# A change to a kernel

A Trainium2 kernel in raw Bass. Each change is traced through the code before it is run; then its result is given, and at the end why.

## The inputs

The reference program's inputs, by name, type and shape:

~~~text
L0_attn_x: float32 [2, 1024, 128]
L0_attn_Wq: float32 [128, 128]
L0_attn_bq: float32 [128]
L0_attn_Wk: float32 [128, 1024]
L0_attn_bk: float32 [1024]
L0_attn_Wv: float32 [128, 1024]
L0_attn_bv: float32 [1024]
L0_attn_Wo: float32 [1024, 128]
L0_attn_bo: float32 [128]
L0_attn_Wc: float32 [8, 64]
L0_ffn_group_centroids: float32 [8, 128]
L0_ffn_expert_centroids: float32 [32, 128]
L0_ffn_bias: float32 [32]
L0_ffn_wg: float32 [32, 128, 256]
L0_ffn_wu: float32 [32, 128, 256]
L0_ffn_wd: float32 [32, 256, 128]
L0_ffn_sg: float32 [128, 256]
L0_ffn_su: float32 [128, 256]
L0_ffn_sd: float32 [256, 128]
~~~

## The kernel

This version passes the check below. Parts that the changes do not touch are left out, as marked.

~~~python
from contextlib import ExitStack
import concourse.bass as bass
from concourse import mybir
F32 = mybir.dt.float32
F32R = mybir.dt.float32r
BF16 = mybir.dt.bfloat16
U32 = mybir.dt.uint32
I32 = mybir.dt.int32
ALU = mybir.AluOpType
ACT = mybir.ActivationFunctionType
AX = mybir.AxisListType
P = 128
B, T, D = 2, 1024, 128
NT = B * T // P
HT = T // P
E, G, K = 32, 8, 4
EG = E // G
KG = G // 2
HID = 256
HC = HID // P
CAP = int(B * T / E * K * 1.25)
PAIR = 2 * CAP
PT = PAIR // P
NPAIR = E // 2
SLOTS = E * CAP
SKIP = 2 * SLOTS
NH, LAT, HD = 16, 64, 8
HG = 4
NG = NH // HG
RW = 32
R0 = 2
VW = LAT + 1
SCALE = 1.0 / 8.0
NEG = -1.0e30
C_ID, C_TRI, C_CS, C_CT, C_I8, C_I32 = 0, 128, 256, 384, 512, 520
C_SQ, C_LQ, C_SK, C_LK, C_S2, C_L2, C_EPS, C_ONE, C_N = 552, 553, 554, 555, 556, 557, 558, 560, 688
ROWS = [(i, c, min(512, (i + 1) * P) if c == 0 else (i - 3) * P) for i in range(HT) for c in range(1 + i // 4)]
NS = 2 * len(ROWS)
CHUNKS = [(j, j * P, 512 - j * P, 0) for j in range(4)] + \
         [(j, max(512, j * P), 1024 - max(512, j * P), 1) for j in range(8)]
NC = len(CHUNKS)
SLOT = HG * NC
def s_steps_at(n):
    return range(3 * (n - 4) // 4, 3 * (n - 3) // 4) if 4 <= n < 36 else range(0)
def program(nc, x, Wq, bq, WkT, bk, Wv, bv, Wo, bo, WcT, gcen, ecen, ebias, wg, wu, wd, sg, su, sd, consts, out):
    xbuf = nc.dram_tensor("xbuf", [SLOTS, D], F32).ap()
    ybuf = nc.dram_tensor("ybuf", [SLOTS, D], F32).ap()
    x_t = x.rearrange("b (n p) d -> p (b n) d", p=P)
    out_t = out.rearrange("b (n p) d -> p (b n) d", p=P)
    with ExitStack() as ctx:
        def sb(name, shape, dt=F32):
            return ctx.enter_context(nc.sbuf_tensor(name, shape, dt))
        def sem(name):
            return ctx.enter_context(nc.semaphore(name))
        PS = ctx.enter_context(nc.psum_tensor("PS", [P, 8, 512], F32))
        def flat(b0, n):
            return PS[:, b0:b0 + n, :].rearrange("p b n -> p (b n)")
# ... lines 58 to 65 left out
        xnT = sb("xnT", [P, NT * P])
        cen = sb("cen", [G + E, D])
        cenn = sb("cenn", [G + E, D])
        cenT = sb("cenT", [P, G + E])
# ... lines 70 to 78 left out
        rn = sb("rn", [P, HT])
        gs = sb("gs", [P, HT, G])
        es = sb("es", [P, HT, E])
# ... lines 82 to 102 left out
        yg = sb("yg", [P, HT, K, D])
# ... lines 104 to 126 left out
        M = sb("M", [P, HT, HG, RW])
        pT = sb("pT", [P, 4, 512])
        rec = sb("rec", [P, 2, 4, 1])
        area_o = sb("area_o", [P, HT * NH * LAT])
        area_v = sb("area_v", [P, HT * NH * VW + P - VW])
        def parts(area, first, *shapes):
            views, at = [], first
            for shape, pattern, sizes in shapes:
                v = area[:, at:at + shape]
                views.append(v.rearrange(pattern, **sizes) if pattern else v)
                at += shape
            assert at <= area.shape[1]
            return views
# ... lines 140 to 144 left out
        xeT0, xeT1 = parts(area_o, 4 * HC * 512, *[(PAIR, None, None)] * 2)
        xeT = [xeT0, xeT1]
        rows = (PAIR, "p (t d) -> p t d", dict(d=D))
        yo0, yo1, oh = parts(area_o, 4 * HC * 512 + 2 * PAIR, rows, rows, (HT * K * E, "p (n e) -> p n e", dict(e=E)))
        yo = [yo0, yo1]
        wkT, = parts(area_o, 0, (NH * LAT, None, None))
        wide = (2 * HID, "p (a n) -> p a n", dict(a=2))
        deep = (2 * HC * D, "p (a c n) -> p a c n", dict(a=2, c=HC))
        wgt0, wgt1, wut0, wut1, wdt0, wdt1, xe0, xe1, pc, geq = parts(
            area_v, 0, wide, wide, wide, wide, deep, deep, rows, rows,
            (HT * K * E, "p (n e) -> p n e", dict(e=E)), (HT * K * G, "p (n e) -> p n e", dict(e=G)))
        wgt, wut, wdt, xe = [wgt0, wgt1], [wut0, wut1], [wdt0, wdt1], [xe0, xe1]
        yT = parts(area_v, 0, (T, None, None), (T, None, None))
        s_const = sem("s_const")
        s_x = sem("s_x")
        s_cen = sem("s_cen")
# ... lines 161 to 164 left out
        s_dve = sem("s_dve")
# ... lines 166 to 176 left out
        xnT_ready = sem("xnT_ready")
        nrm_ready = sem("nrm_ready")
        sc_ready = sem("sc_ready")
        sel_ready = sem("sel_ready")
        gd_ready = sem("gd_ready")
        ge_ready = sem("ge_ready")
        cum_ready = sem("cum_ready")
        slot_ready = sem("slot_ready")
        scat = sem("scat")
# ... lines 186 to 208 left out
        qk_split = sem("qk_split")
# ... lines 210 to 214 left out
        qc_ready = sem("qc_ready")
        st_ready = sem("st_ready")
        exp_done = sem("exp_done")
        pv_done = sem("pv_done")
# ... lines 219 to 222 left out
        wo_ps = sem("wo_ps")
# ... lines 224 to 227 left out
        N_W = 13 * 16
# ... lines 229 to 322 left out
        def _(act):
            act.wait_ge(s_const, 16)
            act.wait_ge(s_cen, 48)
            nc.scalar.activation(cenn[:], cen[:], ACT.Square, accum_out=csq[:, 0:1]).then_inc(s_act, 1)
            act.wait_ge(s_act, 1)
            nc.scalar.activation(csq[:, 1:2], csq[:, 0:1], ACT.Sqrt).then_inc(s_cn, 1)
            def ln(r, H, norms):
                act.wait_ge(ln_stat, r + 1)
                nc.scalar.activation(std[:], mv[:, :, 1], ACT.Sqrt, bias=cst[:, C_EPS:C_EPS + 1]).then_inc(ln_std, 1)
                for q in range(2):
                    act.wait_ge(xnT_ps, 2 * r + q + 1)
                    nc.scalar.activation(xnT[:, H * T + 512 * q:H * T + 512 * q + 512], PS[:, q, :], ACT.Copy)\
                        .then_inc(xnT_ready, 1)
                if norms:
                    for t in range(HT):
                        act.wait_ge(xn_ready, HT * r + t + 1)
                        ins = nc.scalar.activation(sqj[:], xn[:, H * HT + t, :], ACT.Square,
                                                   accum_out=ssq[:, t:t + 1])
                        ins.then_inc(s_act, 1)
                        n_act[0] += 1
                        act.wait_ge(s_act, n_act[0])
                    nc.scalar.activation(nrm[:, H, :], ssq[:], ACT.Sqrt).then_inc(nrm_ready, 1)
            n_act = [1]
            def gates(f):
                act.wait_ge(gd_ready, f + 1)
                nc.scalar.activation(ge[:, f % 2], gd[:, f % 2], ACT.Exp).then_inc(ge_ready, 1)
            def shared(L):
                for q in range(4):
                    for c in range(HC):
                        n = 8 * L + 2 * q + c
                        act.wait_ge(sh_gu, n + 1)
                        if n >= 4:
                            act.wait_ge(sh_h, n - 3)
                        nc.scalar.activation(sil[q % 2][:, c, :], PS[:, 2 + c, :], ACT.Silu).then_inc(sh_sil, 1)
            def experts(L):
                with act.Fori(0, NPAIR // 2) as it:
                    for j in range(2):
                        act.wait_ge(xeT_ps, it * 2 + (NPAIR * L + j + 1))
                        nc.scalar.activation(xeT[j][:], flat(0, 2)[:, 0:PAIR], ACT.Copy).then_inc(xeT_sb, 1)
                        for a in range(2):
                            for c in range(HC):
                                act.wait_ge(gu_ready, it * 8 + (4 * NPAIR * L + 4 * j + 2 * a + c + 1))
                                act.wait_ge(h_ready, it * 8 + (4 * NPAIR * L + 4 * j + 2 * a + c + 1))
                                nc.scalar.activation(sil[a][:, c, 0:CAP], PS[:, 2 + c, 0:CAP], ACT.Silu)\
                                    .then_inc(sil_ready, 1)
            def qk_round(Gi):
                for q, col in ((0, C_SQ), (1, C_SK)):
                    act.wait_ge(qk_ps, 2 * Gi + q + 1)
                    if Gi and q == 0:
                        act.wait_ge(qc_ready, Gi)
                    if Gi and q == 1:
                        act.wait_ge(kz_ready, 16 * HG * Gi)
                    nc.scalar.activation((Qn, Kn)[q][:], flat(2 * q, 2), ACT.Identity,
                                         scale=cst[:, col:col + 1]).then_inc(tq_ready, 1)
            def attention(b):
                for j in range(HT):
                    act.wait_ge(v_ps, HT * b + j + 1)
                    nc.scalar.activation(vs[:, j, 0:8, 0:LAT], PS[:, 2 * (j % 2), :].rearrange("p (h l) -> p h l", l=LAT),
                                         ACT.Copy).then_inc(v_a, 1)
                qk_round(NG * b)
                for g in range(NG):
                    Gi = NG * b + g
                    for n in range(SLOT):
                        N = SLOT * Gi + n
                        if n == 1 and g + 1 < NG:
                            qk_round(Gi + 1)
                        w = CHUNKS[n % NC][2]
                        act.wait_ge(st_ready, N + 1)
                        if N >= 4:
                            act.wait_ge(pv_done, N - 3)
                        nc.scalar.activation(pT[:, N % 4, 0:w], PS[:, 4 + N % 2, 0:w], ACT.Exp).then_inc(exp_done, 1)
                for i in range(HT):
                    n = HT * b + i
                    act.wait_ge(yt_ps, n + 1)
                    if n >= 2:
                        act.wait_ge(wo_ps, n - 1)
                    nc.scalar.activation(yT[i % 2][:, 0:512], PS[:, 2 * (i % 2), :], ACT.Copy).then_inc(yt_a, 1)
            ln(0, 0, True)
            ln(1, 1, True)
            gates(0)
            gates(1)
            shared(0)
            experts(0)
            ln(2, 0, False)
            attention(0)
            ln(3, 0, True)
            gates(2)
            ln(4, 1, False)
            attention(1)
            ln(5, 1, True)
            gates(3)
            shared(1)
            experts(1)
        @block.vector
        def _(dve):
            n_dve = [0]
            def link(ins):
                n_dve[0] += 1
                ins.then_inc(s_dve, 1)
                dve.wait_ge(s_dve, n_dve[0])
# ... lines 423 to 466 left out
            def ln(r, H):
                t0 = H * HT
                for t in range(HT):
                    ins = nc.vector.bn_stats(st[:, t, :], xs[:, t0 + t, :])
                link(ins)
                for t in range(HT):
                    ins = nc.vector.bn_aggr(mv[:, t, :], st[:, t, :])
                ins.then_inc(ln_stat, 1)
                dve.wait_ge(ln_std, r + 1)
                link(nc.vector.reciprocal(rstd[:], std[:]))
                if r >= 2:
                    dve.wait_ge(scat, 32 * 16 * {2: 1, 3: 1, 4: 2, 5: 2}[r])
                for t in range(HT):
                    ts(xn[:, t0 + t, :], xs[:, t0 + t, :], mv[:, t, 0:1], rstd[:, t:t + 1], ALU.subtract, ALU.mult)\
                        .then_inc(xn_ready, 1)
            def route(f, H):
                dve.wait_ge(nrm_ready, f + 1)
                link(ts(rn[:], nrm[:, H, :], 1e-12, None, ALU.max))
                link(nc.vector.reciprocal(rn[:], rn[:]))
                dve.wait_ge(sc_ready, f + 1)
                sc = PS[:, 6, 0:HT * (G + E)].rearrange("p (t n) -> p t n", n=G + E)
                tt(gs[:], sc[:, :, 0:G], rn[:].unsqueeze(2).broadcast_to([P, HT, G]), ALU.mult)
                link(tt(es[:], sc[:, :, G:G + E], rn[:].unsqueeze(2).broadcast_to([P, HT, E]), ALU.mult))
                link(tt(es[:], es[:], ebb[:].unsqueeze(1).broadcast_to([P, HT, E]), ALU.add))
                for t in range(HT):
                    ins = nc.vector.max(v8[:, t, :], gs[:, t, :])
                link(ins)
                for t in range(HT):
                    ins = nc.vector.max_index(i8[:, t, :], v8[:, t, :], gs[:, t, :])
                link(ins)
                link(nc.vector.tensor_copy(idf[:], i8[:, :, 0:KG]))
                link(tt(geq[:], cst[:, C_I8:C_I8 + G].unsqueeze(1).broadcast_to([P, HT * KG, G]),
                        idf[:].rearrange("p t k -> p (t k)").unsqueeze(2).broadcast_to([P, HT * KG, G]), ALU.is_equal))
                link(nc.vector.tensor_reduce(gm[:], geq[:].rearrange("p (t k) g -> p t g k", k=KG), AX.X, ALU.add))
                ts(pen[:], gm[:], 1.0e9, -1.0e9, ALU.mult, ALU.add)
                gmf = gm[:].rearrange("p t g -> p (t g)").unsqueeze(2).broadcast_to([P, HT * G, EG])
                pnf = pen[:].rearrange("p t g -> p (t g)").unsqueeze(2).broadcast_to([P, HT * G, EG])
                mkf = mk[:].rearrange("p t (g e) -> p (t g) e", e=EG)
                link(tt(mkf, es[:].rearrange("p t (g e) -> p (t g) e", e=EG), gmf, ALU.mult))
                link(tt(mkf, mkf, pnf, ALU.add))
                for t in range(HT):
                    ins = nc.vector.max(v8[:, t, :], mk[:, t, :])
                link(ins)
                tt(gd[:, H], v8[:, :, 0:K], v8[:, :, 0:1].broadcast_to([P, HT, K]), ALU.subtract).then_inc(gd_ready, 1)
                for t in range(HT):
                    ins = nc.vector.max_index(i8[:, t, :], v8[:, t, :], mk[:, t, :])
                link(ins)
                link(nc.vector.tensor_copy(eif[:], i8[:, :, 0:K]))
                link(tt(oh[:], cst[:, C_I32:C_I32 + E].unsqueeze(1).broadcast_to([P, HT * K, E]),
                        eif[:].rearrange("p t k -> p (t k)").unsqueeze(2).broadcast_to([P, HT * K, E]), ALU.is_equal))
                with nc.allow_low_precision("zeros and ones"):
                    nc.vector.tensor_reduce(sel[:, H * HT:H * HT + HT, :], oh[:].rearrange("p (t k) e -> p t e k", k=K),
                                            AX.X, ALU.add).then_inc(sel_ready, 1)
                dve.wait_ge(ge_ready, f + 1)
                link(nc.vector.tensor_reduce(gsum[:], ge[:, H], AX.X, ALU.add))
                link(nc.vector.reciprocal(gsum[:], gsum[:]))
                tt(ge[:, H], ge[:, H], gsum[:].unsqueeze(2).broadcast_to([P, HT, K]), ALU.mult)
                dve.wait_ge(cum_ready, f + 1)
                cnt = PS[:, 7, H * HT * E:(H + 1) * HT * E].rearrange("p (t e) -> p t e", e=E)
                link(tt(pc[:].rearrange("p (t k) e -> p t k e", k=K), oh[:].rearrange("p (t k) e -> p t k e", k=K),
                        cnt.unsqueeze(2).broadcast_to([P, HT, K, E]), ALU.mult))
                link(nc.vector.tensor_reduce(pos[:], pc[:], AX.X, ALU.add))
                ts(over[:], pos[:], float(CAP), float(SKIP), ALU.is_gt, ALU.mult)
                ts(keep[:], pos[:], float(CAP), 0.5, ALU.is_le, ALU.mult)
                link(ts(pos[:], pos[:], float(CAP), -1.0, ALU.min, ALU.add))
                link(stt(slf[:], eif[:].rearrange("p t k -> p (t k)"), float(CAP), pos[:], ALU.mult, ALU.add))
                nc.vector.tensor_copy(gidx[:, H, :], slf[:])
                link(tt(gate[:, H, :], ge[:, H].rearrange("p t k -> p (t k)"), keep[:], ALU.mult))
                tt(sidx[:, H, :], slf[:], over[:], ALU.add).then_inc(slot_ready, 1)
            def shared(L):
                for q in range(4):
                    for c in range(HC):
                        n = 8 * L + 2 * q + c
                        dve.wait_ge(sh_sil, n + 1)
                        if n >= 4:
                            dve.wait_ge(sh_y, (n - 4) // 2 + 1)
                        tt(hb[q % 2][:, c, :], sil[q % 2][:, c, :], PS[:, 4 + c, :], ALU.mult).then_inc(sh_h, 1)
                    if q:
                        shared_x(L, q - 1)
                shared_x(L, 3)
# ... lines 547 to 550 left out
            def experts(L):
                with dve.Fori(0, NPAIR // 2) as it:
                    for j in range(2):
                        for a in range(2):
                            for c in range(HC):
                                dve.wait_ge(sil_ready, it * 8 + (4 * NPAIR * L + 4 * j + 2 * a + c + 1))
                                if c == 0:
                                    dve.wait_ge(y_ps, it * 4 + (2 * NPAIR * L + 2 * j + a) + 1)
                                tt(hb[a][:, c, 0:CAP], sil[a][:, c, 0:CAP], PS[:, 4 + c, 0:CAP], ALU.mult)\
                                    .then_inc(h_ready, 1)
                        dve.wait_ge(y_out[j], it * 16 + (16 * NPAIR // 2 * L + 16))
                        for a in range(2):
                            dve.wait_ge(y_ps, it * 4 + (2 * NPAIR * L + 2 * j + a + 3))
                            ya = PS[:, 6 + a, 0:3 * D].rearrange("p (t d) -> p t d", d=D)
                            if a == 0:
                                nc.vector.tensor_copy(yo[j][:, 0:2, :], ya[:, 0:2, :])
                                nc.vector.tensor_copy(yo[j][0:64, 2, :], ya[0:64, 2, :]).then_inc(y_sb, 1)
                            else:
                                nc.vector.tensor_copy(yo[j][64:P, 2, :], ya[64:P, 0, :])
                                nc.vector.tensor_copy(yo[j][:, 3:5, :], ya[:, 1:3, :]).then_inc(y_sb, 1)
            def combine(L, H):
                for t in range(HT):
                    dve.wait_ge(gath[t], 16 * K * (2 * L + H + 1))
                    xt = xs[:, H * HT + t, :]
                    for k in range(K):
                        ins = stt(xt, yg[:, t, k, :], gate[:, H, t * K + k:t * K + k + 1], xt, ALU.mult, ALU.add)
                        if k < K - 1:
                            link(ins)
                    ins.then_inc(comb, 1)
                dve.wait_ge(comb, HT * (2 * L + H + 1))
            def qk_parts(Gi):
                for q, (dst, col) in enumerate(((Qn, C_LQ), (Kn, C_LK))):
                    dve.wait_ge(tq_ready, 2 * Gi + q + 1)
                    stt(dst[:], flat(2 * q, 2), cst[:, col:col + 1], dst[:].bitcast(F32), ALU.mult, ALU.add)\
                        .then_inc(qk_split, 1)
            def row_max(Gi, s):
                i, c, w = ROWS[s // 2]
                hp = s % 2
                dve.wait_ge(s_ready, NS * Gi + s + 1)
                nc.vector.tensor_reduce(mxp[:, i, c, 2 * hp:2 * hp + 2], PS[:, 2 * hp:2 * hp + 2, 0:w], AX.X, ALU.max)\
                    .then_inc(smax, 1)
            def max_parts(Gi):
                dve.wait_ge(smax, NS * Gi + NS)
                link(tt(mxm[:], mxp[:, :, 0, :], mxp[:, :, 1, :], ALU.max))
                if Gi:
                    dve.wait_ge(mt_ready, Gi)
                link(ts(M[:, :, :, 0].bitcast(F32R), mxm[:], -1.0, None, ALU.mult))
                stt(M[:, :, :, 1].bitcast(F32R), mxm[:], -1.0, M[:, :, :, 0], ALU.mult, ALU.subtract)\
                    .then_inc(m_ready, 1)
            def q_with_max(Gi):
                dve.wait_ge(mt_ready, Gi + 1)
                tt(Qc[Gi % 2][:], flat(0, 2), Qn[:].bitcast(F32), ALU.add).then_inc(qc_ready, 1)
            def normalise(Gi, hh, half):
                X = HG * Gi + hh
                dve.wait_ge(pv_done, SLOT * Gi + NC * hh + (4 if half == 0 else NC))
                o = PS[:, 6 + half, :].rearrange("p (t l) -> p t l", l=P)
                link(nc.vector.reciprocal(rec[:, half], o[:, :, LAT:VW]))
                h = (Gi % NG) * HG + hh
                tt(os_[:, 4 * half:4 * half + 4, h * LAT:(h + 1) * LAT], o[:, :, 0:LAT],
                   rec[:, half].broadcast_to([P, 4, LAT]), ALU.mult).then_inc(norm_done, 1)
            def attention(b):
                nc.vector.memset(area_v[:, HT * NH * VW:], 0.0)
                nc.vector.memset(vs[:, :, :, LAT:VW], 1.0)
                for j in range(HT):
                    dve.wait_ge(v_ps, HT * b + j + 1)
                    nc.vector.tensor_copy(vs[:, j, 8:16, 0:LAT],
                                          PS[:, 2 * (j % 2) + 1, :].rearrange("p (h l) -> p h l", l=LAT)).then_inc(v_d, 1)
                qk_parts(NG * b)
                for s in range(NS):
                    row_max(NG * b, s)
                max_parts(NG * b)
                q_with_max(NG * b)
                for g in range(NG):
                    Gi = NG * b + g
                    for n in range(SLOT):
                        if n % NC == 6:
                            normalise(Gi, n // NC, 0)
                        if n % NC == 2 and n > NC:
                            normalise(Gi, n // NC - 1, 1)
                        if g + 1 < NG:
                            if n == 2:
                                qk_parts(Gi + 1)
                            for s in s_steps_at(n):
                                row_max(Gi + 1, s)
                            if n == 36:
                                max_parts(Gi + 1)
                            if n == 39:
                                q_with_max(Gi + 1)
                    normalise(Gi, HG - 1, 1)
                for i in range(HT):
                    n = HT * b + i
                    dve.wait_ge(yt_ps, n + 1)
                    if n >= 2:
                        dve.wait_ge(wo_ps, n - 1)
                    nc.vector.tensor_copy(yT[i % 2][:, 512:1024], PS[:, 2 * (i % 2) + 1, :]).then_inc(yt_d, 1)
                    if i:
                        add_x(b, i - 1)
                add_x(b, HT - 1)
                dve.wait_ge(wo_x, HT * (b + 1))
            def add_x(b, i):
                dve.wait_ge(wo_ps, HT * b + i + 1)
                xt = xs[:, HT * b + i, :]
                tt(xt, PS[:, 6 + i % 2, 0:D], xt, ALU.add).then_inc(wo_x, 1)
            dve.wait_ge(s_x, 64)
            ln(0, 0)
            ln(1, 1)
            route(0, 0)
            route(1, 1)
            fold()
            shared(0)
            experts(0)
            combine(0, 0)
            ln(2, 0)
            attention(0)
            combine(0, 1)
            ln(3, 0)
            route(2, 0)
            ln(4, 1)
            attention(1)
            ln(5, 1)
            route(3, 1)
            shared(1)
            experts(1)
            combine(1, 0)
            combine(1, 1)
        @block.tensor
        def _(pe):
            mm = nc.tensor.matmul
            def ln(r, H):
                for q in range(2):
                    for t in range(4):
                        tile = 4 * q + t
                        pe.wait_ge(xn_ready, HT * r + tile + 1)
                        ins = nc.tensor.transpose(PS[:, q, t * P:(t + 1) * P], xn[:, H * HT + tile, :], ident)
                    ins.then_inc(xnT_ps, 1)
            def scores(r, H):
                pe.wait_ge(xnT_ready, 2 * r + 2)
                for t in range(HT):
                    c0 = (H * HT + t) * P
                    ins = mm(PS[:, 6, t * (G + E):(t + 1) * (G + E)], xnT[:, c0:c0 + P], cenT[:], start=True, stop=True)
                ins.then_inc(sc_ready, 1)
            def counts(f, H):
                pe.wait_ge(sel_ready, f + 1)
                t0, t1 = H * HT, H * HT + HT
                def cols(a, b):
                    return PS[:, 7, a * E:b * E]
                for j in range(t1 - 1):
                    a = max(j + 1, t0)
                    mm(cols(a, t1).rearrange("p (t e) -> p t e", e=E), onesb[:],
                       sel[:, j:j + 1, :].broadcast_to([P, t1 - a, E]), start=(j == 0), stop=False, skip_group_check=True)
                mm(cols(t0, t1), trib[:], sel[:, t0:t1, :].rearrange("p t e -> p (t e)"), start=False, stop=True,
                   skip_group_check=True).then_inc(cum_ready, 1)
            def shared(L):
                def down(q):
                    pe.wait_ge(sh_h, 8 * L + 2 * q + 2)
                    if q >= 2:
                        pe.wait_ge(sh_x, 4 * L + q - 1)
                    for c in range(HC):
                        for t in range(4):
                            ins = mm(PS[:, 6 + q % 2, t * D:(t + 1) * D], hb[q % 2][:, c, t * P:(t + 1) * P], sdw[:, c, :],
                                     start=(c == 0 and t == 0), stop=(c == HC - 1), skip_group_check=True)
                    ins.then_inc(sh_y, 1)
                for q in range(4):
                    for c in range(HC):
                        n = 8 * L + 2 * q + c
                        if q:
                            pe.wait_ge(sh_h, n - 1)
                        rhs = xnT[:, 512 * q:512 * q + 512]
                        mm(PS[:, 2 + c, :], sgw[:, c * P:(c + 1) * P], rhs, start=True, stop=True)
                        mm(PS[:, 4 + c, :], suw[:, c * P:(c + 1) * P], rhs, start=True, stop=True).then_inc(sh_gu, 1)
                    if q:
                        down(q - 1)
                down(3)
            def experts(L):
                pe.wait_ge(sh_x, 4 * L + 4)
                with pe.Fori(0, NPAIR // 2) as it:
                    for j in range(2):
                        pe.wait_ge(x_in[j], it * 16 + (16 * NPAIR // 2 * L + 16))
                        for t in range(PT):
                            ins = nc.tensor.transpose(flat(0, 2)[:, t * P:(t + 1) * P], xe[j][:, t, :], ident)
                        ins.then_inc(xeT_ps, 1)
                        pe.wait_ge(w_in[j], it * 64 + (64 * NPAIR // 2 * L + 64))
                        pe.wait_ge(xeT_sb, it * 2 + (NPAIR * L + j + 1))
                        for a in range(2):
                            gate_up(L, it, j, a)
                            if a:
                                down(L, it, j, 0)
                        down(L, it, j, 1)
# ... lines 739 to 760 left out
            def values(b):
                for j in range(HT):
                    if j >= 2:
                        pe.wait_ge(v_a, HT * b + j - 1)
                        pe.wait_ge(v_d, HT * b + j - 1)
                    for c in range(2):
                        ins = mm(PS[:, 2 * (j % 2) + c, :], xnT[:, (HT * b + j) * P:(HT * b + j + 1) * P],
                                 wv_in[:, 512 * c:512 * c + 512], start=True, stop=True)
                    ins.then_inc(v_ps, 1)
                pe.wait_ge(v_a, HT * (b + 1))
                pe.wait_ge(v_d, HT * (b + 1))
            def qk(Gi):
                b, g = Gi // NG, Gi % NG
                if Gi % NG:
                    pe.wait_ge(qc_ready, Gi)
                gc = slice(g * HG * RW, (g + 1) * HG * RW)
                for q, (w, bias) in enumerate(((wqx, bqx), (wkx, bkx))):
                    for c in range(2):
                        o = PS[:, 2 * q + c, :]
                        mm(o, w[:].rearrange("p h r -> p (h r)")[:, gc], xnT[:, b * T + 512 * c:b * T + 512 * c + 512],
                           start=True, stop=False)
                        ins = mm(o, bias[:, gc], ones2[:], start=False, stop=True)
                    ins.then_inc(qk_ps, 1)
            def s_rows(Gi, s):
                i, c, w = ROWS[s // 2]
                hp = s % 2
                if s == 0:
                    pe.wait_ge(qk_split, 2 * Gi + 2)
                    pe.wait_ge(kz_ready, 16 * HG * (Gi + 1))
                if s >= 2:
                    pe.wait_ge(smax, NS * Gi + s - 1)
                diag = c == i // 4
                for hh in range(2):
                    o = PS[:, 2 * hp + hh, 0:w]
                    ins = mm(o, Qn[:, i * P:(i + 1) * P], Kz[Gi % 2][:, 2 * hp + hh, 512 * c:512 * c + w],
                             start=True, stop=not diag)
                    if diag:
                        ins = mm(o[:, w - P:w], identb[:], causS[:], start=False, stop=True)
                ins.then_inc(s_ready, 1)
            def max_rows(Gi):
                pe.wait_ge(m_ready, Gi + 1)
                for i in range(HT):
                    ins = nc.tensor.transpose(flat(0, 2)[:, i * P:(i + 1) * P], M[:, i].rearrange("p h r -> p (h r)"), ident)
                ins.then_inc(mt_ready, 1)
            def s_cols(Gi, n):
                N = SLOT * Gi + n
                j, t0, w, _ = CHUNKS[n % NC]
                if N >= 2:
                    pe.wait_ge(exp_done, N - 1)
                diag = t0 == j * P
                o = PS[:, 4 + N % 2, 0:w]
                ins = mm(o, Kz[Gi % 2][:, n // NC, j * P:(j + 1) * P], Qc[Gi % 2][:, t0:t0 + w], start=True, stop=not diag)
                if diag:
                    ins = mm(o[:, 0:P], identb[:], causT[:], start=False, stop=True)
                ins.then_inc(st_ready, 1)
            def pv(Gi, n):
                N = SLOT * Gi + n
                j, t0, w, half = CHUNKS[n % NC]
                X = HG * Gi + n // NC
                first = n % NC == (0 if half == 0 else 4)
                if first and X:
                    pe.wait_ge(norm_done, 2 * X - 1 + half)
                pe.wait_ge(exp_done, N + 1)
                h = (Gi % NG) * HG + n // NC
                for k in range(w // P):
                    i = t0 // P + k
                    ins = mm(PS[:, 6 + half, (i % 4) * P:(i % 4 + 1) * P], pT[:, N % 4, k * P:(k + 1) * P],
                             area_v[:, (j * NH + h) * VW:(j * NH + h) * VW + P],
                             start=(first and k == 0), stop=(i == j), skip_group_check=True)
                ins.then_inc(pv_done, 1)
            def attention(b):
                values(b)
                qk(NG * b)
                for s in range(NS):
                    s_rows(NG * b, s)
                max_rows(NG * b)
                for g in range(NG):
                    Gi = NG * b + g
                    pe.wait_ge(qc_ready, Gi + 1)
                    for n in range(SLOT):
                        s_cols(Gi, n)
                        if n >= 2:
                            pv(Gi, n - 2)
                        if g + 1 < NG:
                            if n == 0:
                                qk(Gi + 1)
                            for s in s_steps_at(n):
                                s_rows(Gi + 1, s)
                            if n == 38:
                                max_rows(Gi + 1)
                    pv(Gi, SLOT - 2)
                    pv(Gi, SLOT - 1)
                pe.wait_ge(norm_done, 2 * NH * (b + 1))
                for i in range(HT):
                    n = HT * b + i
                    if i >= 2:
                        pe.wait_ge(yt_a, n - 1)
                        pe.wait_ge(yt_d, n - 1)
                    for c in range(8):
                        ins = nc.tensor.transpose(flat(2 * (i % 2), 2)[:, c * P:(c + 1) * P], os_[:, i, c * P:(c + 1) * P], ident)
                    ins.then_inc(yt_ps, 1)
                    if i:
                        out_proj(b, i - 1)
                out_proj(b, HT - 1)
                pe.wait_ge(wo_x, HT * (b + 1))
            def out_proj(b, i):
# ... lines 867 to 873 left out
                for c in range(8):
                    ins = mm(o, yT[i % 2][:, c * P:(c + 1) * P], wo_in[:, c, :], start=False, stop=(c == 7))
                ins.then_inc(wo_ps, 1)
            pe.wait_ge(s_const, 16)
            pe.wait_ge(s_cst, 1)
            pe.wait_ge(s_cnn, 1)
            nc.tensor.transpose(PS[:, 6, 0:G + E], cenn[:], ident[0:G + E, 0:G + E]).then_inc(s_ct, 1)
            pe.wait_ge(s_w, N_W)
            pe.wait_ge(s_ctc, 1)
            ln(0, 0)
            scores(0, 0)
            ln(1, 1)
            pe.wait_ge(sel_ready, 1)
            scores(1, 1)
            counts(0, 0)
            counts(1, 1)
            pe.wait_ge(slot_ready, 2)
            wc2 = wcT[:].rearrange("p a d -> p (a d)")
            for c in range(8):
# ... lines 893 to 900 left out
            experts(0)
            ln(2, 0)
            pe.wait_ge(xnT_ready, 6)
            attention(0)
            ln(3, 0)
            scores(3, 0)
            counts(2, 0)
            pe.wait_ge(xnT_ready, 8)
            pe.wait_ge(slot_ready, 3)
            ln(4, 1)
            pe.wait_ge(xnT_ready, 10)
            attention(1)
            ln(5, 1)
            scores(5, 1)
            counts(3, 1)
            pe.wait_ge(slot_ready, 4)
            shared(1)
            experts(1)
_INS = ['L0_attn_x', 'L0_attn_Wq', 'L0_attn_bq', 'L0_attn_Wk', 'L0_attn_bk', 'L0_attn_Wv', 'L0_attn_bv', 'L0_attn_Wo',
# ... lines 920 to 952 left out
def kernel(**inputs):
# ... lines 954 to 960 left out
    for name in _INS:
        a = _np.ascontiguousarray(laid.get(name, inputs[name]))
        arrays[f"in_{name}_dram"] = a
        args.append(nc.dram_tensor(f"in_{name}_dram", a.shape, _mybir.dt.from_np(a.dtype), kind="ExternalInput").ap())
    arrays["in_consts_dram"] = shape_constants()
    args.append(nc.dram_tensor("in_consts_dram", (P, C_N), _mybir.dt.float32, kind="ExternalInput").ap())
    args.append(nc.dram_tensor("out_0_dram", (B, T, D), _mybir.dt.float32, kind="ExternalOutput").ap())
# ... lines 968 to 971 left out
~~~

## The check

Each version is built for the chip and then run in the instruction-level simulator with its race detector on. The run must end, and the outputs must be finite and agree with the reference within bounds. A version can fail by a data race, a semaphore race, a deadlock, NaN or inf, wrong values, a read of memory that it has not written, or a refusal by the build. The simulator fills memory that was never written with NaN and refuses most reads of bytes that still belong to an earlier tile.

## Change 1, to the kernel above

~~~diff
--- before.py
+++ after.py
@@ -40,8 +40,11 @@
          [(j, max(512, j * P), 1024 - max(512, j * P), 1) for j in range(8)]
 NC = len(CHUNKS)
 SLOT = HG * NC
-def s_steps_at(n):
-    return range(3 * (n - 4) // 4, 3 * (n - 3) // 4) if 4 <= n < 36 else range(0)
+AT_QK, AT_SPLIT, AT_LN, AT_TR, AT_SC, AT_READ, AT_CNT, AT_S0 = 0, 2, 3, 10, 14, 16, 16, 18
+AT_MAX, AT_MT, AT_QC = AT_S0 + NS, AT_S0 + NS + 2, AT_S0 + NS + 3
+G_COMB, G_LN1, G_LN0, G_ROUTE = 0, 1, NG, NG + 1
+def score_bank(f):
+    return 2 if f == 2 else 6
 def program(nc, x, Wq, bq, WkT, bk, Wv, bv, Wo, bo, WcT, gcen, ecen, ebias, wg, wu, wd, sg, su, sd, consts, out):
     xbuf = nc.dram_tensor("xbuf", [SLOTS, D], F32).ap()
     ybuf = nc.dram_tensor("ybuf", [SLOTS, D], F32).ap()
@@ -145,15 +148,16 @@
         xeT0, xeT1 = parts(area_o, 4 * HC * 512, *[(PAIR, None, None)] * 2)
         xeT = [xeT0, xeT1]
         rows = (PAIR, "p (t d) -> p t d", dict(d=D))
-        yo0, yo1, oh = parts(area_o, 4 * HC * 512 + 2 * PAIR, rows, rows, (HT * K * E, "p (n e) -> p n e", dict(e=E)))
+        yo0, yo1 = parts(area_o, 4 * HC * 512 + 2 * PAIR, rows, rows)
         yo = [yo0, yo1]
         wkT, = parts(area_o, 0, (NH * LAT, None, None))
         wide = (2 * HID, "p (a n) -> p a n", dict(a=2))
         deep = (2 * HC * D, "p (a c n) -> p a c n", dict(a=2, c=HC))
-        wgt0, wgt1, wut0, wut1, wdt0, wdt1, xe0, xe1, pc, geq = parts(
-            area_v, 0, wide, wide, wide, wide, deep, deep, rows, rows,
-            (HT * K * E, "p (n e) -> p n e", dict(e=E)), (HT * K * G, "p (n e) -> p n e", dict(e=G)))
+        wgt0, wgt1, wut0, wut1, wdt0, wdt1, xe0, xe1 = parts(
+            area_v, 0, wide, wide, wide, wide, deep, deep, rows, rows)
         wgt, wut, wdt, xe = [wgt0, wgt1], [wut0, wut1], [wdt0, wdt1], [xe0, xe1]
+        oh, pc, geq = parts(yg[:].rearrange("p t k d -> p (t k d)"), 0, *[(HT * K * E, "p (n e) -> p n e", dict(e=E))] * 2,
+                            (HT * KG * G, "p (n e) -> p n e", dict(e=G)))
         yT = parts(area_v, 0, (T, None, None), (T, None, None))
         s_const = sem("s_const")
         s_x = sem("s_x")
@@ -177,6 +181,7 @@
         xnT_ready = sem("xnT_ready")
         nrm_ready = sem("nrm_ready")
         sc_ready = sem("sc_ready")
+        sc_read = sem("sc_read")
         sel_ready = sem("sel_ready")
         gd_ready = sem("gd_ready")
         ge_ready = sem("ge_ready")
@@ -326,9 +331,10 @@
             nc.scalar.activation(cenn[:], cen[:], ACT.Square, accum_out=csq[:, 0:1]).then_inc(s_act, 1)
             act.wait_ge(s_act, 1)
             nc.scalar.activation(csq[:, 1:2], csq[:, 0:1], ACT.Sqrt).then_inc(s_cn, 1)
-            def ln(r, H, norms):
+            def ln_std_dev(r):
                 act.wait_ge(ln_stat, r + 1)
                 nc.scalar.activation(std[:], mv[:, :, 1], ACT.Sqrt, bias=cst[:, C_EPS:C_EPS + 1]).then_inc(ln_std, 1)
+            def ln_scaled(r, H, norms):
                 for q in range(2):
                     act.wait_ge(xnT_ps, 2 * r + q + 1)
                     nc.scalar.activation(xnT[:, H * T + 512 * q:H * T + 512 * q + 512], PS[:, q, :], ACT.Copy)\
@@ -374,42 +380,56 @@
                         act.wait_ge(kz_ready, 16 * HG * Gi)
                     nc.scalar.activation((Qn, Kn)[q][:], flat(2 * q, 2), ACT.Identity,
                                          scale=cst[:, col:col + 1]).then_inc(tq_ready, 1)
-            def attention(b):
+            def values(b):
+                if b:
+                    act.wait_ge(wo_ps, HT)
                 for j in range(HT):
                     act.wait_ge(v_ps, HT * b + j + 1)
                     nc.scalar.activation(vs[:, j, 0:8, 0:LAT], PS[:, 2 * (j % 2), :].rearrange("p (h l) -> p h l", l=LAT),
                                          ACT.Copy).then_inc(v_a, 1)
-                qk_round(NG * b)
-                for g in range(NG):
-                    Gi = NG * b + g
-                    for n in range(SLOT):
-                        N = SLOT * Gi + n
-                        if n == 1 and g + 1 < NG:
-                            qk_round(Gi + 1)
-                        w = CHUNKS[n % NC][2]
-                        act.wait_ge(st_ready, N + 1)
-                        if N >= 4:
-                            act.wait_ge(pv_done, N - 3)
-                        nc.scalar.activation(pT[:, N % 4, 0:w], PS[:, 4 + N % 2, 0:w], ACT.Exp).then_inc(exp_done, 1)
+            def heads(Gi):
+                for n in range(SLOT):
+                    N = SLOT * Gi + n
+                    if n == AT_QK + 1 and Gi + 1 < B * NG:
+                        qk_round(Gi + 1)
+                    if n == AT_TR + 1 and Gi == G_LN1:
+                        ln_scaled(3, 1, False)
+                    if n == AT_TR + 1 and Gi == G_LN0:
+                        ln_scaled(4, 0, True)
+                    if n == AT_LN + 1 and Gi in (G_LN1, G_LN0):
+                        ln_std_dev({G_LN1: 3, G_LN0: 4}[Gi])
+                    if n == AT_S0 and Gi == G_ROUTE:
+                        gates(2)
+                    w = CHUNKS[n % NC][2]
+                    act.wait_ge(st_ready, N + 1)
+                    if N >= 4:
+                        act.wait_ge(pv_done, N - 3)
+                    nc.scalar.activation(pT[:, N % 4, 0:w], PS[:, 4 + N % 2, 0:w], ACT.Exp).then_inc(exp_done, 1)
+            def out_rows(b):
                 for i in range(HT):
                     n = HT * b + i
                     act.wait_ge(yt_ps, n + 1)
                     if n >= 2:
                         act.wait_ge(wo_ps, n - 1)
                     nc.scalar.activation(yT[i % 2][:, 0:512], PS[:, 2 * (i % 2), :], ACT.Copy).then_inc(yt_a, 1)
-            ln(0, 0, True)
-            ln(1, 1, True)
+            for r, H, norms in ((0, 0, True), (1, 1, True)):
+                ln_std_dev(r)
+                ln_scaled(r, H, norms)
             gates(0)
             gates(1)
             shared(0)
             experts(0)
-            ln(2, 0, False)
-            attention(0)
-            ln(3, 0, True)
-            gates(2)
-            ln(4, 1, False)
-            attention(1)
-            ln(5, 1, True)
+            ln_std_dev(2)
+            ln_scaled(2, 0, False)
+            for b in range(B):
+                values(b)
+                if b == 0:
+                    qk_round(0)
+                for g in range(NG):
+                    heads(NG * b + g)
+                out_rows(b)
+            ln_std_dev(5)
+            ln_scaled(5, 1, True)
             gates(3)
             shared(1)
             experts(1)
@@ -475,18 +495,21 @@
                 dve.wait_ge(ln_std, r + 1)
                 link(nc.vector.reciprocal(rstd[:], std[:]))
                 if r >= 2:
-                    dve.wait_ge(scat, 32 * 16 * {2: 1, 3: 1, 4: 2, 5: 2}[r])
+                    dve.wait_ge(scat, 64 * 16)
                 for t in range(HT):
                     ts(xn[:, t0 + t, :], xs[:, t0 + t, :], mv[:, t, 0:1], rstd[:, t:t + 1], ALU.subtract, ALU.mult)\
                         .then_inc(xn_ready, 1)
-            def route(f, H):
+            def route_scores(f, H):
+                bank = score_bank(f)
                 dve.wait_ge(nrm_ready, f + 1)
                 link(ts(rn[:], nrm[:, H, :], 1e-12, None, ALU.max))
                 link(nc.vector.reciprocal(rn[:], rn[:]))
                 dve.wait_ge(sc_ready, f + 1)
-                sc = PS[:, 6, 0:HT * (G + E)].rearrange("p (t n) -> p t n", n=G + E)
-                tt(gs[:], sc[:, :, 0:G], rn[:].unsqueeze(2).broadcast_to([P, HT, G]), ALU.mult)
-                link(tt(es[:], sc[:, :, G:G + E], rn[:].unsqueeze(2).broadcast_to([P, HT, E]), ALU.mult))
+                sc = PS[:, bank, 0:HT * (G + E)].rearrange("p (t n) -> p t n", n=G + E)
+                link(tt(gs[:], sc[:, :, 0:G], rn[:].unsqueeze(2).broadcast_to([P, HT, G]), ALU.mult))
+                tt(es[:], sc[:, :, G:G + E], rn[:].unsqueeze(2).broadcast_to([P, HT, E]), ALU.mult).then_inc(sc_read, 1)
+            def route_choice(f, H):
+                dve.wait_ge(sc_read, f + 1)
                 link(tt(es[:], es[:], ebb[:].unsqueeze(1).broadcast_to([P, HT, E]), ALU.add))
                 for t in range(HT):
                     ins = nc.vector.max(v8[:, t, :], gs[:, t, :])
@@ -517,12 +540,13 @@
                 with nc.allow_low_precision("zeros and ones"):
                     nc.vector.tensor_reduce(sel[:, H * HT:H * HT + HT, :], oh[:].rearrange("p (t k) e -> p t e k", k=K),
                                             AX.X, ALU.add).then_inc(sel_ready, 1)
+            def route_slots(f, H):
                 dve.wait_ge(ge_ready, f + 1)
                 link(nc.vector.tensor_reduce(gsum[:], ge[:, H], AX.X, ALU.add))
                 link(nc.vector.reciprocal(gsum[:], gsum[:]))
                 tt(ge[:, H], ge[:, H], gsum[:].unsqueeze(2).broadcast_to([P, HT, K]), ALU.mult)
                 dve.wait_ge(cum_ready, f + 1)
-                cnt = PS[:, 7, H * HT * E:(H + 1) * HT * E].rearrange("p (t e) -> p t e", e=E)
+                cnt = PS[:, score_bank(f) + 1, H * HT * E:(H + 1) * HT * E].rearrange("p (t e) -> p t e", e=E)
                 link(tt(pc[:].rearrange("p (t k) e -> p t k e", k=K), oh[:].rearrange("p (t k) e -> p t k e", k=K),
                         cnt.unsqueeze(2).broadcast_to([P, HT, K, E]), ALU.mult))
                 link(nc.vector.tensor_reduce(pos[:], pc[:], AX.X, ALU.add))
@@ -608,35 +632,45 @@
                 h = (Gi % NG) * HG + hh
                 tt(os_[:, 4 * half:4 * half + 4, h * LAT:(h + 1) * LAT], o[:, :, 0:LAT],
                    rec[:, half].broadcast_to([P, 4, LAT]), ALU.mult).then_inc(norm_done, 1)
-            def attention(b):
+            def values(b):
+                if b:
+                    dve.wait_ge(wo_ps, HT)
                 nc.vector.memset(area_v[:, HT * NH * VW:], 0.0)
                 nc.vector.memset(vs[:, :, :, LAT:VW], 1.0)
                 for j in range(HT):
                     dve.wait_ge(v_ps, HT * b + j + 1)
                     nc.vector.tensor_copy(vs[:, j, 8:16, 0:LAT],
                                           PS[:, 2 * (j % 2) + 1, :].rearrange("p (h l) -> p h l", l=LAT)).then_inc(v_d, 1)
-                qk_parts(NG * b)
-                for s in range(NS):
-                    row_max(NG * b, s)
-                max_parts(NG * b)
-                q_with_max(NG * b)
-                for g in range(NG):
-                    Gi = NG * b + g
-                    for n in range(SLOT):
-                        if n % NC == 6:
-                            normalise(Gi, n // NC, 0)
-                        if n % NC == 2 and n > NC:
-                            normalise(Gi, n // NC - 1, 1)
-                        if g + 1 < NG:
-                            if n == 2:
-                                qk_parts(Gi + 1)
-                            for s in s_steps_at(n):
-                                row_max(Gi + 1, s)
-                            if n == 36:
-                                max_parts(Gi + 1)
-                            if n == 39:
-                                q_with_max(Gi + 1)
-                    normalise(Gi, HG - 1, 1)
+            def heads(Gi):
+                for n in range(SLOT):
+                    if n % NC == 6:
+                        normalise(Gi, n // NC, 0)
+                    if n % NC == 2 and n > NC:
+                        normalise(Gi, n // NC - 1, 1)
+                    if Gi + 1 < B * NG:
+                        if n == AT_SPLIT:
+                            qk_parts(Gi + 1)
+                        if AT_S0 <= n < AT_MAX:
+                            row_max(Gi + 1, n - AT_S0)
+                        if n == AT_MAX:
+                            max_parts(Gi + 1)
+                        if n == AT_QC:
+                            q_with_max(Gi + 1)
+                    if n == AT_LN:
+                        if Gi == G_COMB:
+                            combine(0, 1)
+                        if Gi == G_LN1:
+                            ln(3, 1)
+                        if Gi == G_LN0:
+                            ln(4, 0)
+                        if Gi == G_ROUTE:
+                            route_choice(2, 0)
+                    if n == AT_READ and Gi == G_LN0:
+                        route_scores(2, 0)
+                    if n == AT_READ and Gi == G_ROUTE:
+                        route_slots(2, 0)
+                normalise(Gi, HG - 1, 1)
+            def out_rows(b):
                 for i in range(HT):
                     n = HT * b + i
                     dve.wait_ge(yt_ps, n + 1)
@@ -654,21 +688,28 @@
             dve.wait_ge(s_x, 64)
             ln(0, 0)
             ln(1, 1)
-            route(0, 0)
-            route(1, 1)
+            for f in range(2):
+                for step in (route_scores, route_choice, route_slots):
+                    step(f, f)
             fold()
             shared(0)
             experts(0)
             combine(0, 0)
             ln(2, 0)
-            attention(0)
-            combine(0, 1)
-            ln(3, 0)
-            route(2, 0)
-            ln(4, 1)
-            attention(1)
+            for b in range(B):
+                values(b)
+                if b == 0:
+                    qk_parts(0)
+                    for s in range(NS):
+                        row_max(0, s)
+                    max_parts(0)
+                    q_with_max(0)
+                for g in range(NG):
+                    heads(NG * b + g)
+                out_rows(b)
             ln(5, 1)
-            route(3, 1)
+            for step in (route_scores, route_choice, route_slots):
+                step(3, 1)
             shared(1)
             experts(1)
             combine(1, 0)
@@ -683,17 +724,17 @@
                         pe.wait_ge(xn_ready, HT * r + tile + 1)
                         ins = nc.tensor.transpose(PS[:, q, t * P:(t + 1) * P], xn[:, H * HT + tile, :], ident)
                     ins.then_inc(xnT_ps, 1)
-            def scores(r, H):
+            def scores(f, r, H):
                 pe.wait_ge(xnT_ready, 2 * r + 2)
                 for t in range(HT):
                     c0 = (H * HT + t) * P
-                    ins = mm(PS[:, 6, t * (G + E):(t + 1) * (G + E)], xnT[:, c0:c0 + P], cenT[:], start=True, stop=True)
+                    ins = mm(PS[:, score_bank(f), t * (G + E):(t + 1) * (G + E)], xnT[:, c0:c0 + P], cenT[:], start=True, stop=True)
                 ins.then_inc(sc_ready, 1)
             def counts(f, H):
                 pe.wait_ge(sel_ready, f + 1)
                 t0, t1 = H * HT, H * HT + HT
                 def cols(a, b):
-                    return PS[:, 7, a * E:b * E]
+                    return PS[:, score_bank(f) + 1, a * E:b * E]
                 for j in range(t1 - 1):
                     a = max(j + 1, t0)
                     mm(cols(a, t1).rearrange("p (t e) -> p t e", e=E), onesb[:],
@@ -771,8 +812,10 @@
                 pe.wait_ge(v_d, HT * (b + 1))
             def qk(Gi):
                 b, g = Gi // NG, Gi % NG
-                if Gi % NG:
+                if Gi:
                     pe.wait_ge(qc_ready, Gi)
+                if Gi == G_LN1 + 2:
+                    pe.wait_ge(xnT_ready, 8)
                 gc = slice(g * HG * RW, (g + 1) * HG * RW)
                 for q, (w, bias) in enumerate(((wqx, bqx), (wkx, bkx))):
                     for c in range(2):
@@ -785,6 +828,12 @@
                 i, c, w = ROWS[s // 2]
                 hp = s % 2
                 if s == 0:
+                    if Gi == G_LN1 + 1:
+                        pe.wait_ge(xnT_ready, 8)
+                    if Gi == G_LN0 + 1:
+                        pe.wait_ge(sc_read, 3)
+                    if Gi == G_ROUTE + 1:
+                        pe.wait_ge(slot_ready, 3)
                     pe.wait_ge(qk_split, 2 * Gi + 2)
                     pe.wait_ge(kz_ready, 16 * HG * (Gi + 1))
                 if s >= 2:
@@ -828,28 +877,30 @@
                              area_v[:, (j * NH + h) * VW:(j * NH + h) * VW + P],
                              start=(first and k == 0), stop=(i == j), skip_group_check=True)
                 ins.then_inc(pv_done, 1)
-            def attention(b):
-                values(b)
-                qk(NG * b)
-                for s in range(NS):
-                    s_rows(NG * b, s)
-                max_rows(NG * b)
-                for g in range(NG):
-                    Gi = NG * b + g
-                    pe.wait_ge(qc_ready, Gi + 1)
-                    for n in range(SLOT):
-                        s_cols(Gi, n)
-                        if n >= 2:
-                            pv(Gi, n - 2)
-                        if g + 1 < NG:
-                            if n == 0:
-                                qk(Gi + 1)
-                            for s in s_steps_at(n):
-                                s_rows(Gi + 1, s)
-                            if n == 38:
-                                max_rows(Gi + 1)
-                    pv(Gi, SLOT - 2)
-                    pv(Gi, SLOT - 1)
+            def heads(Gi):
+                pe.wait_ge(qc_ready, Gi + 1)
+                for n in range(SLOT):
+                    s_cols(Gi, n)
+                    if n >= 2:
+                        pv(Gi, n - 2)
+                    if Gi + 1 < B * NG:
+                        if n == AT_QK:
+                            qk(Gi + 1)
+                        if AT_S0 <= n < AT_MAX:
+                            s_rows(Gi + 1, n - AT_S0)
+                        if n == AT_MT:
+                            max_rows(Gi + 1)
+                    if n == AT_TR and Gi in (G_LN1, G_LN0):
+                        pe.wait_ge(qk_split, 2 * Gi + 4)
+                        ln(*{G_LN1: (3, 1), G_LN0: (4, 0)}[Gi])
+                    if n == AT_SC and Gi == G_LN0:
+                        scores(2, 4, 0)
+                    if n == AT_CNT and Gi == G_ROUTE:
+                        pe.wait_ge(qk_split, 2 * Gi + 4)
+                        counts(2, 0)
+                pv(Gi, SLOT - 2)
+                pv(Gi, SLOT - 1)
+            def out_rows(b):
                 pe.wait_ge(norm_done, 2 * NH * (b + 1))
                 for i in range(HT):
                     n = HT * b + i
@@ -881,10 +932,10 @@
             pe.wait_ge(s_w, N_W)
             pe.wait_ge(s_ctc, 1)
             ln(0, 0)
-            scores(0, 0)
+            scores(0, 0, 0)
             ln(1, 1)
-            pe.wait_ge(sel_ready, 1)
-            scores(1, 1)
+            pe.wait_ge(sc_read, 1)
+            scores(1, 1, 1)
             counts(0, 0)
             counts(1, 1)
             pe.wait_ge(slot_ready, 2)
@@ -901,17 +952,18 @@
             experts(0)
             ln(2, 0)
             pe.wait_ge(xnT_ready, 6)
-            attention(0)
-            ln(3, 0)
-            scores(3, 0)
-            counts(2, 0)
-            pe.wait_ge(xnT_ready, 8)
-            pe.wait_ge(slot_ready, 3)
-            ln(4, 1)
-            pe.wait_ge(xnT_ready, 10)
-            attention(1)
+            for b in range(B):
+                values(b)
+                if b == 0:
+                    qk(0)
+                    for s in range(NS):
+                        s_rows(0, s)
+                    max_rows(0)
+                for g in range(NG):
+                    heads(NG * b + g)
+                out_rows(b)
             ln(5, 1)
-            scores(5, 1)
+            scores(3, 5, 1)
             counts(3, 1)
             pe.wait_ge(slot_ready, 4)
             shared(1)
~~~

### Trace

1. The diff, hunk by hunk.
 - Constants: `s_steps_at` becomes slot numbers. `score_bank(f)` gives bank 2 for f=2 and bank 6 otherwise.
 - Views: `oh`, `pc` and `geq` move from `area_o`/`area_v` into `yg`.
 - New semaphore `sc_read`.
 - ACT: `ln` is split; `heads`, `values` and `out_rows` replace `attention`, with `ln_std_dev`, `ln_scaled` and `gates` placed inside `heads`.
 - DVE: the `scat` wait becomes 64*16; `route` becomes scores, choice and slots; `combine`, `ln` and route parts go into `heads`.
 - PE: `scores` and `counts` take `score_bank`; `qk` and `s_rows` get new waits; `heads` carries ln(3,1), ln(4,0), scores and counts.
 - The top-level sequences of all three engines change. The printed diff changes nothing in the left-out DMA helpers.

2. Numbers. `ROWS` has 4 + 8 = 12 entries, so NS=24; NC=12 and SLOT=48. Then AT_MAX=42, AT_MT=44, AT_QC=45, all below 48. Row steps occupy n=18..41. `G_LN1`=1, `G_LN0`=4, `G_ROUTE`=5.

3. Views. `yg` has 8*4*128 = 4096 columns. `oh` and `pc` take 1024 each, and `geq` takes HT*KG*G = 256, which matches its use `[P, HT*KG, G]`. The end is 2304, inside the assert.
 - Can a gather overwrite `oh`? Routes 0 and 1 finish before the expert results that layer 0 gathers need. Route 2 runs at Gi=5, after `combine(0, 1)` at Gi=0 waited on every `gath[t]` and then on `comb`. Route 3 precedes the layer 1 experts. The lifetimes are disjoint.

4. Layer 0 routing. PE now waits `sc_read` 1 before scores of f=1 overwrite bank 6. The increment sits on the `es` read, and the `gs` read before it is linked, so both bank-6 reads are over. `gs` is linked and `es` is waited through `sc_read` before `route_choice`. `counts(1, 1)` needs `sel_ready` 2, which DVE reaches only after `route_slots(0, 0)` read bank 7.

5. Group 1, ln(3,1): does it hang?
 - DVE at n=3 stops for `ln_std` 4. ACT supplies it at n=4, after exp 0..3, which need s_cols 0..3 and older pv only. The previous group's last normalise is already on DVE's past.
 - PE at n=10 waits `qk_split` 4, made by DVE at n=2, then transposes into banks 0 and 1. ACT copies at its n=11; its exp 10 needs pv 6, issued by PE at n=8.
 - `s_rows(2, 0)` waits `xnT_ready` 8 before overwriting the banks. The circle does not exist.

6. Group 4, ln(4,0) and scores.
 - PE at n=10 waits `qk_split` 12. At n=14 scores waits `xnT_ready` 10 (ACT n=11) and writes bank 2, whose qk data the split has consumed.
 - pv 12, issued at n=14, needs normalise at DVE n=6, which follows ln at n=3 and depends on pv 3.
 - `route_scores` at DVE n=16 waits `nrm_ready` 3 and `sc_ready` 3, both reachable.
 - `s_rows(5, 0)` waits `sc_read` 3, so bank 2 is free. `xnT` half 0 is overwritten here; its last batch 0 reader was qk(3), while qk(4) and later read half 1.

7. Group 5, routing. DVE n=3 does the choice, giving `gd_ready` 3 and `sel_ready` 3. PE n=16 waits `qk_split` 14 and writes counts into bank 3.
 - DVE n=16 waits `ge_ready` 3, which ACT makes before exp 18. That needs exp 17, whose `pv_done` requirement reaches pv 13, while s_cols 17 follows pv 14 in PE's program. The half-1 pv of the next head (n=16) needs normalise at DVE n=14, already issued. PE stops at n=18 for `slot_ready` 3, which DVE then supplies. No engine waits in a ring, and bank 3 is read before it is rewritten.

8. Ordinary slots, middle and last. At n=18 normalise needs pv 15, which PE issues at n=17. Row s at PE waits `smax` s-1, two DVE rows back. `max_parts` at n=42 follows all 24 rows; PE transposes at n=44, DVE adds at n=45. normalise at 42 needs pv 39, issued at PE n=41; pv 40 needs DVE's n=38 normalise. Group 7 has no successor and all three engines guard with `Gi + 1 < B * NG`.

9. Batch boundary: does out_rows(0) overwrite banks 0 and 1 under `q_with_max(4)`? PE waits `norm_done` 32, whose increment comes from a DVE instruction after that add. The Trainium skill's tensor and PSUM pages call VectorE's queue strict FIFO, but issue order alone is not completion. The final normalise's reciprocal is linked after the add, and its multiply also follows it; the vector page warns that the wait for the pipe to empty is not a visibility fence for data. Here the hazard is a read followed by another engine's write: DVE's linked wait on the reciprocal covers the add before it, and the waited `norm_done` increment sits on the later multiply, so the overwrite is after the read.

10. values(1). New `wo_ps` HT waits on ACT and DVE protect `yT`, which shares `area_v` with the values, until the output matmuls have read it. PE's context line `pe.wait_ge(wo_x, HT * (b + 1))` covers banks 6 and 7. `wo_x` 8 also follows the last transposed copies, since output matmuls must consume them; the precise wait is in the left-out part of `out_proj`.
 - Is `Qc[0]` or `Kz[0]` for Gi=4 rewritten early? `qk_parts(4)` on DVE follows the last normalise of Gi=2, which waited on all its pv, hence all its s_cols. A layout that follows `qk_split` is therefore ordered.

11. Scatter wait. `scat` 64*16 covers both layer 0 halves (32*16 each by the old factors) before `xn` is rewritten. Layer 1 increments can begin only after `slot_ready` 3 at Gi=5, later than ln(4)'s wait, so they cannot fill it. ln(5) sees a count already met.

12. Left-out lines. `scatter`, `gather` and the layout of `Kz` are not visible, so their queue placement cannot be checked. Were scatter of f=2 ahead of the layout for Gi=4 or Gi=5 on one queue, the kernel would hang; the printed lines do not show this.

13. Weighing. No printed access is left open and no ring of waits appears. The riskiest new access is counts in bank 3 inside group 5, closed by `pe.wait_ge(slot_ready, 3)` before `s_rows(6, 0)` and `qk_split` 14 before it. A hang through unseen queue order is the main residual risk. The forecast is a pass.

Verdict before the run: it passes the check (chance of passing: 77 in 100).

### Result

The version passed the check.

## Why change 1 passed

A near version failed with a data race:

~~~text
RaceCondition: Single-core race (core 0)
READ(area_v) without proper synchronization with prior op WRITE(area_v) which is DVE instruction #811, but this READ is only synchronized with DVE instructions through #790.
Prior Instruction I-4027 : DVE TensorTensor wait:S[s_dve]>=172 out=[dt.float32@area_v_set+5376:[[8383, 128], [1, 256]]] in=[dt.float32@cst_set+512:[[688, 128], [0, 32], [1, 8]], dt.float32@idf_set:[[32, 128], [1, 32], [0, 8]]] op=AluOpType.is_equal  update:S[s_dve]++1
[cut]
~~~

From that version to this one:

~~~diff
--- before.py
+++ after.py
@@ -149,13 +149,14 @@
         xeT = [xeT0, xeT1]
         rows = (PAIR, "p (t d) -> p t d", dict(d=D))
-        yo0, yo1, oh = parts(area_o, 4 * HC * 512 + 2 * PAIR, rows, rows, (HT * K * E, "p (n e) -> p n e", dict(e=E)))
+        yo0, yo1 = parts(area_o, 4 * HC * 512 + 2 * PAIR, rows, rows)
         yo = [yo0, yo1]
         wkT, = parts(area_o, 0, (NH * LAT, None, None))
         wide = (2 * HID, "p (a n) -> p a n", dict(a=2))
         deep = (2 * HC * D, "p (a c n) -> p a c n", dict(a=2, c=HC))
-        wgt0, wgt1, wut0, wut1, wdt0, wdt1, xe0, xe1, pc, geq = parts(
-            area_v, 0, wide, wide, wide, wide, deep, deep, rows, rows,
-            (HT * K * E, "p (n e) -> p n e", dict(e=E)), (HT * K * G, "p (n e) -> p n e", dict(e=G)))
+        wgt0, wgt1, wut0, wut1, wdt0, wdt1, xe0, xe1 = parts(
+            area_v, 0, wide, wide, wide, wide, deep, deep, rows, rows)
         wgt, wut, wdt, xe = [wgt0, wgt1], [wut0, wut1], [wdt0, wdt1], [xe0, xe1]
+        oh, pc, geq = parts(yg[:].rearrange("p t k d -> p (t k d)"), 0, *[(HT * K * E, "p (n e) -> p n e", dict(e=E))] * 2,
+                            (HT * KG * G, "p (n e) -> p n e", dict(e=G)))
         yT = parts(area_v, 0, (T, None, None), (T, None, None))
         s_const = sem("s_const")
~~~

The fragile place is the routing scratch. `route_choice(2, 0)` now runs inside `heads` at `Gi == G_ROUTE`, while PE still issues `pv` matmuls that read `area_v`. Before the change `route(2, 0)` ran between the two `attention` calls, where `area_v` held no live values: PE met `pe.wait_ge(slot_ready, 3)` before `attention(1)`.

The line that keeps the move right is `oh, pc, geq = parts(yg[:]...)`. `yg` is free then: DVE ran `combine(0, 1)` at `G_COMB`, and layer 1 gathers need expert rows that come later.

The near version kept `geq` in `area_v`. Its offset is 2048 + 1024 + 1280 + 1024 = 5376, exactly the message's `area_v_set+5376` with 256 columns. The write is the `is_equal` of `route_choice`. The racing READ is likely a `pv` matmul: in group 5 the heads are 4 to 7, and for j=5 heads 4 to 6 start at 5460, 5525 and 5590, inside 5376 to 5632. For head 4 no wait orders the two: PE issues that `pv` at n=11, before any wait that covers the write. Heads 5 and 6 come after the `sel_ready` 3 wait of `counts(2, 0)` at n=16, so they are ordered behind the write and would only read overwritten values.

The rule comes from the message: a read needs synchronisation with the prior write of the same bytes of a buffer. The architecture page of the Trainium skill likewise says engines run in parallel unless a semaphore separates them. Overwritten values on a chip: not run.

The trace in hindsight. The forecast was right. Step 3 decided it: it traced the new home of `oh`, `pc` and `geq` and found the `yg` lifetimes disjoint. It never asked what the old home would have done beside `pv`, and step 13 named the bank 3 counts as riskiest instead.

Step 5 is false in one number: "PE at n=10 waits `qk_split` 4". The code has `2 * Gi + 4`, which is 6 for Gi=1; the closing still holds, since `qk_parts(2)` at DVE n=2 brings the count to 6.

Steps 10 and 12 rested on the left-out part of `out_proj` and on the left-out layout of `Kz`, `scatter` and `gather`; step 3 also leans on `gather`. The pass settles the queue-order hang doubted in step 12 for the simulator only.

To carry over. When a stage is moved to overlap another, list every scratch view it writes and check whether the buffer under that view is live for the stage it now runs beside, then check the lifetime of any new home.
